# A change to a kernel

A Trainium2 kernel in raw Bass. Each change is traced through the code before it is run; then its result is given, and at the end why.

## The inputs

From the reference program:

~~~python
kernel_name = 'mk_flamingo_gated_d1_seqx_r4_ea1c3d'
~~~

The reference program's inputs, by name, type and shape:

~~~text
x: float32 [8, 256, 512]
ctx_2048: float32 [8, 256, 512]
g_xattn: float32 [1]
g_ffn: float32 [1]
L0_ffn_w1: float32 [2048, 512]
L0_ffn_b1: float32 [2048]
L0_ffn_w2: float32 [512, 2048]
L0_ffn_b2: float32 [512]
~~~

## The kernel

This version passes the check below. Parts that the changes do not touch are left out, as marked.

~~~python
from contextlib import ExitStack
import concourse.bass as bass
from concourse import mybir
F32 = mybir.dt.float32
BF16 = mybir.dt.bfloat16
F16 = mybir.dt.float16
ACT = mybir.ActivationFunctionType
ALU = mybir.AluOpType
AX = mybir.AxisListType
P = 128
B, S, D = 8, 256, 512
H, HD = 16, 32
INNER = 2048
NT = S // P
NC = D // P
NI = INNER // P
NN = INNER // 512
PAIRS = H // 2
GROUPS = H // 4
# ... lines 20 to 31 stand in the diff
EPS_RMS = 1e-6
EPS_Q = 1e-5
QMAX = 127.0
ROUND16 = 1536.0
class Batch:
    def __init__(self, n, half, parity):
        self.n, self.half, self.par = n, half, parity
def hold(eng, passed, sem, value):
    eng.wait_ge(sem, value)
    if not isinstance(value, int):
        eng.sem_inc(passed, 1)
class Chain:
    def __init__(self, eng, passed, sem):
        self.passed = passed
# ... lines 46 to 52 left out
    def hold(self):
        hold(self.eng, self.passed, self.sem, self.base + self.count)
    def link(self, ins):
        self.mark(ins)
        self.hold()
def pipeline(eng, step, chain=None):
    step(Batch(0, 0, 0), attn=True, ffn=False, prep=True)
    rounds = (B - 2) // 2
    before = chain.count if chain else 0
# ... lines 62 to 72 left out
def build(nc, x, ctxT, ctx, g_xattn, g_ffn, w1T, b1, w2T, b2, out):
    with ExitStack() as stack:
        def sb(name, shape, dt=F32):
            return stack.enter_context(nc.sbuf_tensor(name, shape, dt))
        def sem(name):
            return stack.enter_context(nc.semaphore(name))
        ident_f = sb("ident_f", [P, P])
        ident_b = sb("ident_b", [P, P], BF16)
        ident_h = sb("ident_h", [P, P], F16)
        ones_f = sb("ones_f", [P, P])
        mask = sb("mask", [P, P], BF16)
        minus_half = sb("minus_half", [P, 2])
# ... lines 85 to 90 left out
        b2_gated = sb("b2_gated", [P, D])
# ... lines 92 to 94 left out
        mag = sb("mag", [P, 2])
        w_scale = sb("w_scale", [P, 2])
        inv_w = sb("inv_w", [P, 1])
# ... lines 98 to 102 left out
        q_stack = [sb(f"q_stack{i}", [P, H, S], F16) for i in range(2)]
        exp_scale = [sb(f"exp_scale{i}", [P, 1]) for i in range(2)]
        x_mid = [sb(f"x_mid{i}", [P, NT, D]) for i in range(2)]
# ... lines 106 to 114 left out
        kh = sb("kh", [P, NC, S], F16)
        kl = sb("kl", [P, NC, S], F16)
        qh = sb("qh", [P, NC, S], F16)
        ql = sb("ql", [P, NC, S], F16)
        neg_max = sb("neg_max", [P, NT, H])
# ... lines 120 to 126 stand in the diff
        mv_y = sb("mv_y", [P, NT, 2])
        w_y = sb("w_y", [P, NT])
        gain_y = sb("gain_y", [P, NT])
        xc = sb("xc", [P, NT, D])
        amax_y = sb("amax_y", [P, NT])
        lim_y = sb("lim_y", [P, NT])
        inv_y = sb("inv_y", [P, NT])
        qs_y = sb("qs_y", [P, NT])
        dq_y = sb("dq_y", [P, NT])
        inv_dq = sb("inv_dq", [P, NT])
        rest_dq = sb("rest_dq", [P, NT])
        dq_parts = sb("dq_parts", [P, NT, 3, 3], BF16)
        dq_partsT = sb("dq_partsT", [BIAS, NT, P], BF16)
        y_int = sb("y_int", [P, NT, D], F16)
        yT = sb("yT", [P, NC, NT, P], F16)
        h = [sb(f"h{t}", [P, INNER]) for t in range(NT)]
        junk = sb("junk", [P, INNER], BF16)
        ssq = sb("ssq", [P, NT])
# ... lines 145 to 150 left out
        dq_h = sb("dq_h", [P, NT])
        h_int = [sb(f"h_int{t}", [P, INNER], F16) for t in range(NT)]
        hT = [sb(f"hT{t}", [P, NI, P], F16) for t in range(NT)]
        y_out = [sb(f"y_out{t}", [P, D]) for t in range(NT)]
# ... lines 155 to 161 stand in the diff
        dq_ps = ps_f[1][0:BIAS, 256:384].bitcast(BF16).rearrange("p (t q) -> p t q", q=P)
        o_group = ps_f[1][:, :].rearrange("p (t h e) -> p t h e", t=NT, e=2 * HD)
        consts_made = sem("consts_made")
        pick_made = sem("pick_made")
# ... lines 166 to 170 left out
        mag_added = sem("mag_added")
        mag_spread = sem("mag_spread")
        b1_split = sem("b1_split")
        b1_placed = sem("b1_placed")
        scales_made = sem("scales_made")
        b2_done = sem("b2_done")
# ... lines 177 to 188 left out
        qh_ready = sem("qh_ready")
        ql_ready = sem("ql_ready")
# ... lines 191 to 196 left out
        scores_used = sem("scores_used")
        max_split = sem("max_split")
        max_turned = sem("max_turned")
        max_ready = sem("max_ready")
        shifted_ready = sem("shifted_ready")
        exp_done = sem("exp_done")
        probs_ready = sem("probs_ready")
        pv_ready = sem("pv_ready")
        oT_ready = sem("oT_ready")
        o_ready = sem("o_ready")
        att_ready = sem("att_ready")
        mid_ready = sem("mid_ready")
        stats_y = sem("stats_y")
        gain_y_ready = sem("gain_y_ready")
        y_int_ready = sem("y_int_ready")
        lim_y_ready = sem("lim_y_ready")
        dq_split = sem("dq_split")
        bias_ready = sem("bias_ready")
        mid_gated = sem("mid_gated")
        y_turned = sem("y_turned")
        yT_ready = sem("yT_ready")
        up_ready = sem("up_ready")
        gelu_done = sem("gelu_done")
        ssq_done = sem("ssq_done")
# ... lines 221 to 226 left out
        passed = {e: sem(f"passed_{e}") for e in ("sp", "pool", "dve")}
# ... lines 228 to 237 left out
        def _(sp):
# ... lines 239 to 281 left out
            for part in range(1, 3):
                rows = slice(3 * part, 3 * part + 3)
# ... lines 284 to 294 left out
            def step(b, attn, ffn, prep):
                nxt = Batch(b.n + 1, b.half + b.par, 1 - b.par)
# ... lines 297 to 313 left out
        def _(pool):
# ... lines 315 to 330 left out
            pool.memset(ones_f[:], 1.0).then_inc(consts_made, 1)
            pool.memset(v_aug[:], 1.0).then_inc(consts_made, 1)
            order.link(pool.memset(minus_half[:], -0.5))
            def copy_v(b):
                hold(pool, passed['pool'], v_loaded, 16 * (b.n + 1))
                if isinstance(b.n, int) and b.n == 0:
                    pool.wait_ge(consts_made, 6)
                    hold(pool, passed['pool'], tanh_done, 1)
                else:
                    hold(pool, passed['pool'], pv_ready, PAIRS * b.n)
                pool.tensor_scalar(v_aug[:, :, :, 0:HD], v_in[:], tanhs[:, 0:1], 0.0,
                                   ALU.mult, ALU.add).then_inc(v_ready, 1)
            def norm1(n):
                hold(pool, passed['pool'], stats_q, n + 1)
                pool.tensor_tensor(rstd_q[:], var_q[:], minus_half[:], ALU.pow).then_inc(rstd_ready, 1)
            def reduce_k(n):
                hold(pool, passed['pool'], k_amax_ready, n + 1)
                pool.partition_all_reduce(k_top[:], k_amax[:], P,
                                          bass.bass_isa.ReduceOp.max).then_inc(k_top_ready, 1)
            def k_high(b):
                hold(pool, passed['pool'], k_scale_ready, b.n + 1)
                if not (isinstance(b.n, int) and b.n == 0):
                    hold(pool, passed['pool'], k_stacked[1 - b.par], STACKED * (b.half + b.par))
                pool.tensor_scalar(kh[:], kT[:], k_scale[:], 0.0, ALU.mult,
                                   ALU.add).then_inc(kh_ready, 1)
# ... lines 356 to 358 left out
            def rms_h(f, t):
# ... lines 360 to 366 left out
                order.link(pool.tensor_scalar(lim_h[:, at], lim_h[:, at], EPS_Q, None, ALU.max))
                order.link(pool.tensor_tensor(inv_h[:, at], lim_h[:, at], minus_one[:, 0:1], ALU.pow))
                order.link(pool.tensor_scalar(inv_h[:, at], inv_h[:, at], QMAX, 0.0, ALU.mult, ALU.add))
                order.link(pool.tensor_tensor(qs_h[:, at], gain_h[:, at], inv_h[:, at], ALU.mult))
                pool.tensor_scalar(dq_h[:, at], lim_h[:, at], w_scale[:, 1:2], 0.0, ALU.mult, ALU.add)
# ... lines 372 to 395 stand in the diff
                        diag = pT[p % 4][:, j, :].rearrange("p (s q) -> p s q", q=P)[:, 0::2, :]
                        last = pool.affine_select(out=diag, in_=diag, pattern=[[0, 2], [1, P]],
                                                  compare_op=ALU.is_ge, fill=0.0, base=0,
                                                  channel_multiplier=-1)
                    last.then_inc(probs_ready, 1)
                def add_residual(g):
                    hold(pool, passed['pool'], att_ready, GROUPS * n + g + 1)
                    if g == 0:
                        hold(pool, passed['pool'], x_loaded[b.par], 16 * (b.half + 1))
# ... lines 405 to 437 stand in the diff
        def _(act):
            act.wait_ge(small_loaded, 64)
            act.activation(tanhs[:], gates[:], ACT.Tanh).then_inc(tanh_done, 1)
            def q_high(b):
                for half in range(2):
                    act.wait_ge(q_turned, 2 * b.n + half + 1)
                    if half == 0 and not (isinstance(b.n, int) and b.n == 0):
                        act.wait_ge(q_stacked[1 - b.par], STACKED * (b.half + b.par))
                    act.activation(qh[:, 2 * half:2 * half + 2, :],
                                   ps_q[half][:],
                                   ACT.Copy).then_inc(qh_ready, 1)
            q_high(Batch(0, 0, 0))
            def step(b, attn, ffn, prep):
                n, f = b.n, b.n - 1
                def sign(piece):
                    act.wait_ge(w_loaded[piece % 2], 16 * (piece // 2 + 1))
# ... lines 454 to 504 stand in the diff
                            turn_h(t, half)
            pipeline(act, step)
# ... lines 507 to 520 stand in the diff
                        for t in range(NT):
                            last = pe.transpose(ps_q[half][:, k, t * P:(t + 1) * P],
                                                xn[:, t, c * P:(c + 1) * P], ident_f[:])
                    last.then_inc(q_turned, 1)
            def scores(b, p):
                n = b.n
# ... lines 527 to 540 stand in the diff
                    pe.matmul(s[:, P:CAUSAL], q[:, P:S], k[:, 0:S], start=False, stop=False,
                              skip_group_check=True)
                    for at in (0, S):
                        last = pe.matmul(s[:, at:at + P], ident_b[:], mask[:],
                                         start=False, stop=at == S, skip_group_check=True)
                last.then_inc(scores_ready, 1)
            def turn_max(b):
                pe.wait_ge(max_split, b.n + 1)
                for t in range(NT):
                    last = pe.transpose(maxT_ps[:, t * P:(t + 1) * P], max_hl[:, t, :], ident_h[:])
                last.then_inc(max_turned, 1)
            def shifted(b, p):
                n = b.n
                if p == 0:
# ... lines 555 to 564 stand in the diff
                last.then_inc(shifted_ready, 1)
            def times_v(b, p, prep):
                n = b.n
# ... lines 568 to 578 stand in the diff
                                         v_aug[:, k, 2 * p + j, :], pT[p % 4][:, j, keys],
                                         start=k == 0, stop=k == 1)
                last.then_inc(pv_ready, 1)
            def turn_back(b, p):
                n, g = b.n, p // 2
                pe.wait_ge(oT_ready, PAIRS * n + p + 1)
                if p % 2 == 0:
                    if g:
                        pe.wait_ge(att_ready, GROUPS * n + g)
                    elif not (isinstance(n, int) and n == 0):
# ... lines 589 to 595 stand in the diff
                pe.wait_ge(y_int_ready, NT * f + t + 1)
                if t == 0:
                    pe.wait_ge(y_done, NT * f + CREDIT)
                else:
                    pe.wait_ge(att_ready, GROUPS * (f + 1))
                    pe.wait_ge(dq_split, f + 1)
# ... lines 602 to 607 left out
                last.then_inc(y_turned, 1)
            def up(f, k):
                t, part = k // NN, k % NN
                if k == 0:
                    pe.wait_ge(yT_ready, NT * f + 1)
                elif k == 1:
                    pe.wait_ge(bias_ready, f + 1)
                else:
                    pe.wait_ge(gelu_done, NT * NN * f + k - 1)
# ... lines 617 to 620 left out
                if k == 0:
                    pe.wait_ge(bias_ready, f + 1)
                pe.matmul(ps_f[k % 2][:, :], dq_partsT[:, t, :], b1_parts[:, cols],
                          start=False, stop=True).then_inc(up_ready, 1)
            def turn_h(f, t, half):
                if half:
                    pe.wait_ge(hT_ready, 2 * (NT * f + t) + 1)
                else:
                    pe.wait_ge(h_int_ready, NT * f + t + 1)
                    if t == 0:
                        pe.wait_ge(gelu_done, NT * NN * (f + 1))
# ... lines 632 to 638 left out
            def down(f, t, chunks=range(NI)):
                if chunks[0] == 0:
                    pe.wait_ge(hT_ready, 2 * (NT * f + t) + 2)
                for i in chunks:
                    last = pe.matmul(ps_f[0][:, :], hT[t][:, i, :], w2_sign[:, i, :],
                                     start=i == 0, stop=i == NI - 1)
                if chunks[-1] == NI - 1:
                    last.then_inc(down_ready, 1)
# ... lines 647 to 706 stand in the diff
            order = Chain(dve, passed['dve'], dve_order)
            order.per_round = 2 * DVE_LINKS
            def stats1(n, half, par):
# ... lines 710 to 714 left out
            def stats1_sum(n):
# ... lines 716 to 719 left out
                dve.tensor_scalar(var_q[:], mv_q[:, :, 1], EPS_LN, None, ALU.add).then_inc(stats_q, 1)
            def norm1(n, par):
                dve.wait_ge(rstd_ready, n + 1)
                if not (isinstance(n, int) and n == 0):
                    dve.wait_ge(q_turned, 2 * n)
                for t in range(NT):
                    last = dve.tensor_scalar(xn[:, t, :], x_in[par][:, t, :], mv_q[:, t, 0:1],
                                             rstd_q[:, t:t + 1], ALU.subtract, ALU.mult)
                last.then_inc(xn_ready, 1)
            def q_low(b):
                for half in range(2):
                    dve.wait_ge(qh_ready, 2 * b.n + half + 1)
# ... lines 732 to 734 left out
                    dve.tensor_tensor(ql[:, two, :], ps_q[half][:],
                                      qh[:, two, :], ALU.subtract).then_inc(ql_ready, 1)
# ... lines 737 to 750 left out
            def k_scales(par):
# ... lines 752 to 755 left out
                dve.tensor_scalar(k_scale[:], k_scale[:], K_TOP, None,
                                  ALU.mult).then_inc(k_scale_ready, 1)
            def k_low(b):
# ... lines 759 to 761 left out
                dve.scalar_tensor_tensor(out=kl[:], in0=kT[:], scalar=k_scale[:], in1=kh[:],
                                         op0=ALU.mult, op1=ALU.subtract).then_inc(kl_ready, 1)
            def row_max(n, p):
# ... lines 765 to 776 stand in the diff
                order.mark(dve.tensor_copy(max_hl[:, :, 0:H], neg_max[:]))
                order.wait()
                dve.tensor_tensor(max_hl[:, :, H:2 * H], neg_max[:], max_hl[:, :, 0:H],
                                  ALU.subtract).then_inc(max_split, 1)
            def spread_max(n, par):
                dve.wait_ge(max_turned, n + 1)
                order.mark(dve.tensor_copy(maxT[PARTS * HD:P, :], maxT_ps))
                order.wait()
                for heads in (slice(0, 4), slice(4, H)):
                    dve.tensor_copy(q_stack[par][PARTS * HD:P, heads, :],
                                    maxT[PARTS * HD:P, None, :].to_broadcast((
                                        2 * H, heads.stop - heads.start, S))).then_inc(max_ready, 1)
            def scale_att(n, g):
                dve.wait_ge(o_ready, GROUPS * n + g + 1)
                order.mark(dve.reciprocal(inv_sum[:], o_group[:, :, :, HD]))
                order.wait()
                if not (isinstance(n, int) and n == 0):
                    dve.wait_ge(mid_ready, GROUPS * (n - 1) + g + 1)
                dve.tensor_tensor(
                    att[:, :, g * P:(g + 1) * P].rearrange("p t (h e) -> p t h e", e=HD),
                    o_group[:, :, :, 0:HD], inv_sum[:, :, :, None].to_broadcast((P, NT, 4, HD)),
                    ALU.mult).then_inc(att_ready, 1)
            def y_sums(n, par):
                dve.wait_ge(mid_ready, GROUPS * (n + 1))
                for t in range(NT):
                    order.mark(dve.bn_stats(bn_y[:, t, :], x_mid[par][:, t, :]))
            def y_stats():
                order.hold()
                for t in range(NT):
                    order.mark(dve.bn_aggr(mv_y[:, t, :], bn_y[:, t, :]))
            def y_centre(par):
                order.wait()
                dve.tensor_scalar(w_y[:], mv_y[:, :, 1], D * (1 + EPS_RMS), D * EPS_RMS * EPS_LN,
                                  ALU.mult, ALU.add).then_inc(stats_y, 1)
# ... lines 811 to 816 left out
            def y_limit(n):
                dve.wait_ge(gain_y_ready, n + 1)
# ... lines 819 to 825 left out
                dve.sem_inc(lim_y_ready, 1)
            def y_round(n):
# ... lines 828 to 832 left out
                if not (isinstance(n, int) and n == 0):
                    dve.wait_ge(y_turned, NT * n)
                for t in range(NT):
                    dve.tensor_scalar(y_int[:, t, :], xc[:, t, :], qs_y[:, t:t + 1], ROUND16,
                                      ALU.mult, ALU.add).then_inc(y_int_ready, 1)
            def largest_h(f, t):
                dve.wait_ge(gelu_done, NN * (NT * f + t + 1))
                dve.tensor_reduce(amax_h[:, t:t + 1], h[t][:], AX.X, ALU.max,
                                  apply_absolute_value=True).then_inc(amax_h_ready, 1)
            def finish(f, par, t):
                dve.wait_ge(down_ready, NT * f + t + 1)
                dve.wait_ge(mid_gated, f + 1)
                dve.wait_ge(out_stored[t], 16 * (f + CREDIT))
                dve.scalar_tensor_tensor(out=y_out[t][:], in0=ps_f[0][:, :], scalar=dq_h[:, t:t + 1],
                                         in1=x_mid[par][:, t, :], op0=ALU.mult,
                                         op1=ALU.add).then_inc(y_done, 1)
            def weights(pieces):
                for piece in pieces:
                    dve.wait_ge(w_loaded[piece % 2], 16 * (piece // 2 + 1))
                    dve.tensor_reduce(mag_part[:, piece // 4, piece % 4:piece % 4 + 1],
                                      h[piece % 2][:], AX.X, ALU.add,
                                      apply_absolute_value=True).then_inc(w_summed, 1)
            def add_weights():
                dve.wait_ge(w_summed, 8)
                dve.tensor_reduce(mag[:], mag_part[:], AX.X, ALU.add).then_inc(mag_added, 1)
                dve.tensor_scalar(b2_gated[:], b2_row[:], tanhs[:, 1:2], None,
                                  ALU.mult).then_inc(b2_done, 1)
            def weight_scales():
                dve.wait_ge(mag_spread, 1)
# ... lines 862 to 867 left out
                dve.tensor_scalar(w_scale[:, 1:2], w_scale[:, 1:2], tanhs[:, 1:2], None,
                                  ALU.mult).then_inc(scales_made, 1)
            def split_b1():
# ... lines 871 to 876 left out
                dve.tensor_tensor(b1_part[1], b1_rest[:], b1_part[0], ALU.subtract).then_inc(b1_split, 1)
# ... lines 878 to 881 left out
            norm1(0, 0)
            k_exponent(0)
            k_scales(0)
            q_low(Batch(0, 0, 0))
# ... lines 886 to 893 stand in the diff
                nxt = Batch(n + 1, b.half + b.par, other)
# ... lines 895 to 960 stand in the diff
def kernel(x, ctx_2048, g_xattn, g_ffn, L0_ffn_w1, L0_ffn_b1, L0_ffn_w2, L0_ffn_b2):
    import numpy as np
    import concourse.bacc as bacc
# ... lines 964 to 983 left out
~~~

## The check

Each version is built for the chip and then run in the instruction-level simulator with its race detector on. The run must end, and the outputs must be finite and agree with the reference within bounds. A version can fail by a data race, a semaphore race, a deadlock, NaN or inf, wrong values, a read of memory that it has not written, or a refusal by the build. The simulator fills memory that was never written with NaN and refuses most reads of bytes that still belong to an earlier tile. The race detector takes semaphore waits and drains, with what follows from them, as order. Queue order serves between TensorE's matmuls and transposes, except in the row-tile case below; on another engine it does not order a compute instruction's write after an earlier compute instruction's read, whatever the distance. It also counts as data races, when nothing orders them, two engines on one PSUM bank and 32-partition quadrant, reads included; two matmuls from different row tiles of one tiling mode into one bank and quadrant; and two Pool instructions in which different Q7 cores both read or both write the same 16 partitions, the cores being counted from each operand's start partition. A wait on an engine's compute instruction covers its earlier compute instructions. Most reads of SBUF or PSUM bytes last written under another tensor's name are refused, padding included.

## Change 1, to the kernel above

~~~diff
--- before.py
+++ after.py
@@ -20,12 +20,10 @@
 CAUSAL = P + S
 SCALE = float(HD) ** -0.5
 PARTS = 3
-EARLY = 4
 STACKED = 16 * 4 * PARTS
 K_TOP = 16.0
 TINY = 1e-30
 MASKED = -1.0e30
-TURN_H = {1: (0, 0), 2: (0, 1), 5: (1, 0), 6: (1, 1)}
 BIAS = 9
 CREDIT = 1
 EPS_LN = 1e-5
@@ -120,7 +118,7 @@
         max_hl = sb("max_hl", [P, NT, 2 * H], F16)
         maxT = sb("maxT", [P, S], F16)
         pT = [sb(f"pT{i}", [P, 2, CAUSAL]) for i in range(4)]
-        oT = [sb(f"oT{i}", [P, S]) for i in range(2)]
+        oT = [sb(f"oT{i}", [P, S]) for i in range(4)]
         inv_sum = sb("inv_sum", [P, NT, 4])
         att = sb("att", [P, NT, D])
         bn_y = sb("bn_y", [P, NT, 6])
@@ -155,7 +153,7 @@
         ps_s = [stack.enter_context(nc.psum_tensor(f"ps_s{i}", [P, 2, 512], F32)) for i in range(2)]
         ps_q = [stack.enter_context(nc.psum_tensor(f"ps_q{i}", [P, 2, S], F32)) for i in range(2)]
         ps_f = [stack.enter_context(nc.psum_tensor(f"ps_f{i}", [P, 512], F32)) for i in range(2)]
-        maxT_ps = ps_s[0][0:2 * H, 0, CAUSAL:512].bitcast(F16)
+        maxT_ps = ps_s[1][0:2 * H, 0, CAUSAL:512].bitcast(F16)
         mag_ps = ps_f[0][:, 0:2]
         b1_part = [h_int[i][0:BIAS].bitcast(BF16) for i in range(2)]
         ps_o = ps_f[1][:, :].rearrange("p (t e) -> p t e", t=NT)
@@ -372,24 +370,30 @@
             def round_h(f, t):
                 pool.tensor_scalar(h_int[t][:], h[t][:], qs_h[:, t:t + 1], ROUND16,
                                    ALU.mult, ALU.add).then_inc(h_int_ready, 1)
+            def scale_y(n):
+                hold(pool, passed['pool'], stats_y, n + 1)
+                pool.tensor_tensor(gain_y[:], w_y[:], minus_half[:], ALU.pow).then_inc(gain_y_ready, 1)
+                hold(pool, passed['pool'], lim_y_ready, n + 1)
+                order.link(pool.tensor_scalar(inv_dq[:], inv_y[:], inv_w[:], 0.0, ALU.mult, ALU.add))
+                def thrice(v):
+                    return v[:, :, None].to_broadcast((P, NT, 3))
+                order.link(pool.tensor_scalar(dq_parts[:, :, :, 0], thrice(inv_dq), 1.0, 0.0,
+                                              ALU.mult, ALU.add))
+                order.link(pool.tensor_tensor(rest_dq[:], inv_dq[:], dq_parts[:, :, 0, 0], ALU.subtract))
+                order.link(pool.tensor_scalar(dq_parts[:, :, :, 1], thrice(rest_dq), 1.0, 0.0,
+                                              ALU.mult, ALU.add))
+                pool.tensor_tensor(dq_parts[:, :, :, 2], thrice(rest_dq), dq_parts[:, :, :, 1],
+                                   ALU.subtract).then_inc(dq_split, 1)
+            def add_b2(f, par):
+                if isinstance(f, int) and f == 0:
+                    pool.wait_ge(b2_done, 1)
+                hold(pool, passed['pool'], y_int_ready, NT * (f + 1))
+                pool.tensor_tensor(x_mid[par][:], x_mid[par][:],
+                                   b2_gated[:, None, :].to_broadcast((P, NT, D)),
+                                   ALU.add).then_inc(mid_gated, 1)
             def step(b, attn, ffn, prep):
                 n, f = b.n, b.n - 1
                 nxt = Batch(n + 1, b.half + b.par, 1 - b.par)
-                if attn:
-                    copy_v(b)
-                if prep:
-                    reduce_k(n + 1)
-                    norm1(n + 1)
-                if prep:
-                    k_high(nxt)
-                if ffn:
-                    rms_h(f, 0)
-                    round_h(f, 0)
-                if ffn and not attn:
-                    rms_h(f, 1)
-                    round_h(f, 1)
-                if not attn:
-                    return
                 def mask_probs(p):
                     hold(pool, passed['pool'], exp_done, PAIRS * n + p + 1)
                     for j in range(2):
@@ -405,33 +409,32 @@
                     cols = slice(g * P, (g + 1) * P)
                     pool.tensor_tensor(x_mid[b.par][:, :, cols], x_in[b.par][:, :, cols],
                                        att[:, :, cols], ALU.add).then_inc(mid_ready, 1)
-                for p in range(PAIRS):
-                    mask_probs(p)
-                    if ffn and p == 1:
-                        rms_h(f, 1)
-                        round_h(f, 1)
-                    if p >= 3 and p % 2:
-                        add_residual((p - 3) // 2)
-                add_residual(GROUPS - 1)
-                hold(pool, passed['pool'], stats_y, n + 1)
-                pool.tensor_tensor(gain_y[:], w_y[:], minus_half[:], ALU.pow).then_inc(gain_y_ready, 1)
-                hold(pool, passed['pool'], lim_y_ready, n + 1)
-                order.link(pool.tensor_scalar(inv_dq[:], inv_y[:], inv_w[:], 0.0, ALU.mult, ALU.add))
-                def thrice(v):
-                    return v[:, :, None].to_broadcast((P, NT, 3))
-                order.link(pool.tensor_scalar(dq_parts[:, :, :, 0], thrice(inv_dq), 1.0, 0.0,
-                                              ALU.mult, ALU.add))
-                order.link(pool.tensor_tensor(rest_dq[:], inv_dq[:], dq_parts[:, :, 0, 0], ALU.subtract))
-                order.link(pool.tensor_scalar(dq_parts[:, :, :, 1], thrice(rest_dq), 1.0, 0.0,
-                                              ALU.mult, ALU.add))
-                pool.tensor_tensor(dq_parts[:, :, :, 2], thrice(rest_dq), dq_parts[:, :, :, 1],
-                                   ALU.subtract).then_inc(dq_split, 1)
-                if isinstance(n, int) and n == 0:
-                    hold(pool, passed['pool'], b2_done, 1)
-                hold(pool, passed['pool'], y_int_ready, NT * (n + 1))
-                pool.tensor_tensor(x_mid[b.par][:], x_mid[b.par][:],
-                                   b2_gated[:, None, :].to_broadcast((P, NT, D)),
-                                   ALU.add).then_inc(mid_gated, 1)
+                def round_tile(t):
+                    rms_h(f, t)
+                    round_h(f, t)
+                if attn:
+                    copy_v(b)
+                    for p in range(4):
+                        mask_probs(p)
+                if ffn:
+                    add_b2(f, 1 - b.par)
+                if prep:
+                    reduce_k(n + 1)
+                    norm1(n + 1)
+                    k_high(nxt)
+                if ffn:
+                    round_tile(0)
+                    round_tile(1)
+                if attn:
+                    mask_probs(4)
+                    add_residual(0)
+                    mask_probs(5)
+                    add_residual(1)
+                    mask_probs(6)
+                    mask_probs(7)
+                    add_residual(2)
+                    add_residual(3)
+                    scale_y(n)
             order.per_round = 2 * POOL_LINKS
             pipeline(pool, step, order)
         @block.scalar
@@ -454,51 +457,87 @@
                     dst = w1_sign[:, piece, :] if piece < 4 else \
                         w2_sign[:, 4 * (piece - 4):4 * (piece - 3), :].rearrange("p i n -> p (i n)")
                     act.activation(dst, h[piece % 2][:], ACT.Sign).then_inc(w_signed, 1)
-                if ffn:
-                    for t in range(NT):
-                        act.wait_ge(y_turned, NT * f + t + 1)
-                        act.activation(yT[:, :, t, :], ps_f[t][:, 0:256].bitcast(F16)
-                                       .rearrange("p (c q) -> p c q", q=P), ACT.Copy,
-                                       bias=-ROUND16).then_inc(yT_ready, 1)
-                    act.activation(dq_partsT[:], dq_ps, ACT.Copy).then_inc(bias_ready, 1)
-                    for t in range(NT):
-                        for part in range(NN):
-                            act.wait_ge(up_ready, NN * (NT * f + t) + part + 1)
-                            act.activation(h[t][:, part * 512:(part + 1) * 512],
-                                           ps_f[part % 2][:, :], ACT.Gelu,
-                                           scale=dq_y[:, t:t + 1]).then_inc(gelu_done, 1)
-                        act.wait_ge(gelu_done, NN * (NT * f + t + 1))
-                        act.activation(junk[:], h[t][:], ACT.Square,
-                                       accum_out=ssq[:, t:t + 1]).then_inc(ssq_done, 1)
-                if prep:
-                    q_high(Batch(n + 1, b.half + b.par, 1 - b.par))
+                def turn_y(t):
+                    act.wait_ge(y_turned, NT * f + t + 1)
+                    act.activation(yT[:, :, t, :], ps_f[t][:, 0:256].bitcast(F16)
+                                   .rearrange("p (c q) -> p c q", q=P), ACT.Copy,
+                                   bias=-ROUND16).then_inc(yT_ready, 1)
+                def gelu(k):
+                    t, part = k // NN, k % NN
+                    act.wait_ge(up_ready, NT * NN * f + k + 1)
+                    act.activation(h[t][:, part * 512:(part + 1) * 512], ps_f[k % 2][:, :], ACT.Gelu,
+                                   scale=dq_y[:, t:t + 1]).then_inc(gelu_done, 1)
+                def square(t):
+                    act.wait_ge(gelu_done, NN * (NT * f + t + 1))
+                    act.activation(junk[:], h[t][:], ACT.Square,
+                                   accum_out=ssq[:, t:t + 1]).then_inc(ssq_done, 1)
+                def exp(p):
+                    act.wait_ge(shifted_ready, PAIRS * n + p + 1)
+                    if p >= 4:
+                        act.wait_ge(pv_ready, PAIRS * n + p - 3)
+                    elif not (isinstance(n, int) and n == 0):
+                        act.wait_ge(pv_ready, PAIRS * (n - 1) + p + 5)
+                    act.activation(pT[p % 4][:], ps_s[0][:, :, 0:CAUSAL], ACT.Exp,
+                                   scale=exp_scale[b.par][:]).then_inc(exp_done, 1)
                 def keep_oT(p):
                     act.wait_ge(pv_ready, PAIRS * n + p + 1)
-                    if p >= 2:
-                        act.wait_ge(o_ready, GROUPS * n + (p - 2) // 2 + 1)
-                    act.activation(oT[p % 2][:], ps_q[p % 2][:, 0, :], ACT.Copy).then_inc(oT_ready, 1)
+                    if p >= 4:
+                        act.wait_ge(o_ready, GROUPS * n + (p - 4) // 2 + 1)
+                    elif not (isinstance(n, int) and n == 0):
+                        act.wait_ge(o_ready, GROUPS * (n - 1) + p // 2 + 3)
+                    act.activation(oT[p % 4][:], ps_q[p % 2][:, 0, :], ACT.Copy).then_inc(oT_ready, 1)
                 def turn_h(t, half):
                     act.wait_ge(h_turned, 2 * (NT * f + t) + half + 1)
                     act.activation(hT[t][:, 8 * half:8 * half + 8, :],
                                    ps_f[0][:, :].bitcast(F16).rearrange("p (i q) -> p i q", q=P),
                                    ACT.Copy, bias=-ROUND16).then_inc(hT_ready, 1)
                 if attn:
-                    for p in range(PAIRS):
-                        if p >= 3:
-                            keep_oT(p - 3)
-                        act.wait_ge(shifted_ready, PAIRS * n + p + 1)
-                        if p >= 4:
-                            act.wait_ge(pv_ready, PAIRS * n + p - 3)
-                        elif not (isinstance(n, int) and n == 0):
-                            act.wait_ge(pv_ready, PAIRS * (n - 1) + p + 5)
-                        act.activation(pT[p % 4][:], ps_s[p % 2][:, :, 0:CAUSAL], ACT.Exp,
-                                       scale=exp_scale[b.par][:]).then_inc(exp_done, 1)
-                        if not ffn:
-                            sign(p)
-                        elif p in TURN_H:
-                            turn_h(*TURN_H[p])
-                    for p in range(PAIRS - 3, PAIRS):
-                        keep_oT(p)
+                    exp(0)
+                    exp(1)
+                    keep_oT(0)
+                    exp(2)
+                    keep_oT(1)
+                    exp(3)
+                    keep_oT(2)
+                if ffn:
+                    for t in range(NT):
+                        turn_y(t)
+                    act.activation(dq_partsT[:], dq_ps, ACT.Copy).then_inc(bias_ready, 1)
+                if not ffn:
+                    sign(0)
+                    sign(1)
+                if attn:
+                    keep_oT(3)
+                if ffn:
+                    for k in range(4):
+                        gelu(k)
+                    square(0)
+                    gelu(4)
+                if prep:
+                    q_high(Batch(n + 1, b.half + b.par, 1 - b.par))
+                if ffn:
+                    for k in range(5, 8):
+                        gelu(k)
+                    square(1)
+                if attn:
+                    exp(4)
+                    if ffn:
+                        turn_h(0, 0)
+                        turn_h(0, 1)
+                    exp(5)
+                    keep_oT(4)
+                    exp(6)
+                    keep_oT(5)
+                    if ffn:
+                        turn_h(1, 0)
+                    exp(7)
+                    keep_oT(6)
+                    if ffn:
+                        turn_h(1, 1)
+                    keep_oT(7)
+                    if not ffn:
+                        for piece in range(2, 8):
+                            sign(piece)
                 else:
                     for t in range(NT):
                         for half in range(2):
@@ -507,14 +546,10 @@
         @block.tensor
         def _(pe):
             pe.wait_ge(consts_made, 6)
-            def turn_q(b, ffn):
+            def turn_q(b):
                 pe.wait_ge(xn_ready, b.n + 1)
                 if not (isinstance(b.n, int) and b.n == 0):
-                    if ffn:
-                        pe.wait_ge(oT_ready, PAIRS * (b.n - 1))
-                    else:
-                        pe.wait_ge(ql_ready, 2 * b.n)
-                        pe.wait_ge(qh_ready, 2 * b.n)
+                    pe.wait_ge(oT_ready, PAIRS * (b.n - 1) + 4)
                 for half in range(2):
                     for k in range(2):
                         c = 2 * half + k
@@ -527,14 +562,13 @@
                 if p == 0:
                     pe.wait_ge(k_stacked[b.par], STACKED * (b.half + 1))
                     pe.wait_ge(q_stacked[b.par], STACKED * (b.half + 1))
-                if p < 2:
-                    if not (isinstance(n, int) and n == 0):
-                        pe.wait_ge(exp_done, PAIRS * (n - 1) + p + 7)
-                else:
-                    pe.wait_ge(scores_used, PAIRS * n + p - 1)
+                if p:
+                    pe.wait_ge(scores_used, PAIRS * n + p)
+                elif not (isinstance(n, int) and n == 0):
+                    pe.wait_ge(max_ready, 2 * n - 1)
                 rows = slice(0, PARTS * HD)
                 for j in range(2):
-                    s, q, k = ps_s[p % 2][:, j, :], q_stack[b.par][rows, 2 * p + j], \
+                    s, q, k = ps_s[1][:, j, :], q_stack[b.par][rows, 2 * p + j], \
                         k_stack[b.par][rows, 2 * p + j]
                     pe.matmul(s[:, 0:P], q[:, 0:P], k[:, 0:P], start=True, stop=False,
                               skip_group_check=True)
@@ -555,10 +589,10 @@
                     pe.wait_ge(max_ready, 2 * n + 1)
                 elif p == 2:
                     pe.wait_ge(max_ready, 2 * n + 2)
-                if p >= 2:
-                    pe.wait_ge(exp_done, PAIRS * n + p - 1)
+                if p or not (isinstance(n, int) and n == 0):
+                    pe.wait_ge(exp_done, PAIRS * n + p)
                 for j in range(2):
-                    s, q, k = ps_s[p % 2][:, j, :], q_stack[b.par][:, 2 * p + j], \
+                    s, q, k = ps_s[0][:, j, :], q_stack[b.par][:, 2 * p + j], \
                         k_stack[b.par][:, 2 * p + j]
                     pe.matmul(s[:, 0:S], k[:, 0:P], q[:, 0:S], start=True, stop=True)
                     last = pe.matmul(s[:, S:CAUSAL], k[:, P:S], q[:, P:S], start=True, stop=True)
@@ -568,11 +602,14 @@
                 pe.wait_ge(probs_ready, PAIRS * n + p + 1)
                 if p == 0:
                     pe.wait_ge(v_ready, n + 1)
-                if p >= 2:
+                if p in (4, 5) and prep:
+                    pe.wait_ge(ql_ready, 2 * (n + 1) + p - 3)
+                    pe.wait_ge(qh_ready, 2 * (n + 1) + p - 3)
+                elif p >= 2 or not (isinstance(n, int) and n == 0):
                     pe.wait_ge(oT_ready, PAIRS * n + p - 1)
-                elif prep:
-                    pe.wait_ge(ql_ready, 2 * (n + 1) + p + 1)
-                    pe.wait_ge(qh_ready, 2 * (n + 1) + p + 1)
+                else:
+                    pe.wait_ge(ql_ready, p + 1)
+                    pe.wait_ge(qh_ready, p + 1)
                 for k, keys, queries in ((0, slice(0, S), slice(0, S)), (1, slice(S, CAUSAL), slice(P, S))):
                     for j in range(2):
                         last = pe.matmul(ps_q[p % 2][2 * HD * j:2 * HD * (j + 1), 0, queries],
@@ -589,7 +626,7 @@
                         pe.wait_ge(gelu_done, NT * NN * n)
                 for t in range(NT):
                     last = pe.transpose(ps_o[:, t, (p % 2) * P:(p % 2) * P + P],
-                                        oT[p % 2][:, t * P:(t + 1) * P], ident_f[:])
+                                        oT[p % 4][:, t * P:(t + 1) * P], ident_f[:])
                 if p % 2:
                     last.then_inc(o_ready, 1)
             def turn_y(f, t):
@@ -647,60 +684,97 @@
             def step(b, attn, ffn, prep):
                 n, f = b.n, b.n - 1
                 nxt = Batch(n + 1, b.half + b.par, 1 - b.par)
+                if attn:
+                    shifted(b, 0)
+                    shifted(b, 1)
+                    times_v(b, 0, prep)
+                    shifted(b, 2)
+                    times_v(b, 1, prep)
+                    shifted(b, 3)
+                    times_v(b, 2, prep)
+                    shifted(b, 4)
                 if ffn:
                     for t in range(NT):
                         turn_y(f, t)
-                for k in range(8):
-                    if attn and k + EARLY < PAIRS:
-                        scores(b, k + EARLY)
-                    if ffn:
+                    up(f, 0)
+                if attn:
+                    times_v(b, 3, prep)
+                if ffn:
+                    for k in range(1, 5):
                         up(f, k)
-                    if prep and k == 4:
-                        turn_q(nxt, ffn)
+                if prep:
+                    turn_q(nxt)
+                if ffn:
+                    for k in range(5, 8):
+                        up(f, k)
                 if attn:
-                    turn_max(b)
-                    for p in range(PAIRS):
-                        shifted(b, p)
-                        if p >= 2:
-                            times_v(b, p - 2, prep)
-                        if p >= 3:
-                            turn_back(b, p - 3)
-                        if ffn and p in TURN_H:
-                            turn_h(f, *TURN_H[p])
-                        if ffn and p == 3:
-                            down(f, 0)
-                    times_v(b, PAIRS - 2, prep)
-                    turn_back(b, PAIRS - 3)
+                    turn_back(b, 0)
+                    turn_back(b, 1)
+                    if ffn:
+                        turn_h(f, 0, 0)
+                    times_v(b, 4, prep)
+                    if ffn:
+                        turn_h(f, 0, 1)
+                    shifted(b, 5)
                     if prep:
                         scores(nxt, 0)
-                    times_v(b, PAIRS - 1, prep)
-                    turn_back(b, PAIRS - 2)
+                    turn_back(b, 2)
+                    turn_back(b, 3)
                     if prep:
                         scores(nxt, 1)
-                    if ffn:
-                        down(f, 1, range(4))
-                    turn_back(b, PAIRS - 1)
-                    if ffn:
-                        down(f, 1, range(4, NI))
-                    if not ffn:
-                        pe.wait_ge(mag_added, 1)
-                        pe.matmul(mag_ps, ones_f[:], mag[:], start=True,
-                                  stop=True).then_inc(mag_spread, 1)
-                        pe.wait_ge(scales_made, 1)
-                    if prep:
-                        for p in range(2, EARLY):
-                            scores(nxt, p)
+                    times_v(b, 5, prep)
+                    shifted(b, 6)
+                    if ffn:
+                        down(f, 0, range(8))
+                    if prep:
+                        scores(nxt, 2)
+                    if ffn:
+                        down(f, 0, range(8, NI))
+                    turn_back(b, 4)
+                    times_v(b, 6, prep)
+                    shifted(b, 7)
+                    if prep:
+                        scores(nxt, 3)
+                    turn_back(b, 5)
+                    if ffn:
+                        turn_h(f, 1, 0)
+                    times_v(b, 7, prep)
+                    if ffn:
+                        turn_h(f, 1, 1)
+                    turn_back(b, 6)
+                    if prep:
+                        scores(nxt, 4)
+                    turn_back(b, 7)
+                    if prep:
+                        scores(nxt, 5)
+                    if ffn:
+                        down(f, 1, range(5))
+                    if prep:
+                        scores(nxt, 6)
+                    if ffn:
+                        down(f, 1, range(5, 10))
+                    if prep:
+                        scores(nxt, 7)
+                    if ffn:
+                        down(f, 1, range(10, NI))
+                    if prep:
+                        turn_max(nxt)
                 else:
                     for t in range(NT):
                         for half in range(2):
                             turn_h(f, t, half)
                         down(f, t)
                 if not ffn:
+                    pe.wait_ge(mag_added, 1)
+                    pe.matmul(mag_ps, ones_f[:], mag[:], start=True,
+                              stop=True).then_inc(mag_spread, 1)
+                    pe.wait_ge(scales_made, 1)
                     pe.wait_ge(w_signed, 8)
                     pe.wait_ge(b1_placed, 32)
-            turn_q(Batch(0, 0, 0), False)
-            for p in range(EARLY):
+            turn_q(Batch(0, 0, 0))
+            for p in range(PAIRS):
                 scores(Batch(0, 0, 0), p)
+            turn_max(Batch(0, 0, 0))
             pipeline(pe, step)
         @block.vector
         def _(dve):
@@ -765,12 +839,12 @@
                 dve.wait_ge(scores_ready, PAIRS * n + p + 1)
                 if p == 0 and not (isinstance(n, int) and n == 0):
                     dve.wait_ge(max_split, n)
-                s = ps_s[p % 2]
+                s = ps_s[1]
                 for t, cols in ((0, slice(0, P)), (1, slice(P, CAUSAL))):
                     last = dve.tensor_reduce(neg_max[:, t, 2 * p:2 * p + 2], s[:, :, cols], AX.X,
                                              ALU.max, negate=True)
                 last.then_inc(scores_used, 1)
-            def split_max(n, par):
+            def split_max(n):
                 dve.wait_ge(scores_used, PAIRS * (n + 1))
                 if not (isinstance(n, int) and n == 0):
                     dve.wait_ge(max_turned, n)
@@ -886,8 +960,10 @@
             k_low(Batch(0, 0, 0))
             dve.wait_ge(tanh_done, 1)
             split_b1()
-            for p in range(EARLY):
+            for p in range(PAIRS):
                 row_max(0, p)
+            split_max(0)
+            spread_max(0, 0)
             def step(b, attn, ffn, prep):
                 n, f = b.n, b.n - 1
                 other = 1 - b.par
@@ -895,66 +971,57 @@
                 if prep:
                     k_largest(n + 1)
                     stats1(n + 1, nxt.half, other)
-                if attn:
-                    row_max(n, 4)
-                if prep:
                     stats1_sum(n + 1)
-                if attn:
-                    row_max(n, 5)
-                if prep:
                     k_exponent(n + 1)
-                if attn:
-                    row_max(n, 6)
-                if prep:
                     norm1(n + 1, other)
                     k_scales(other)
-                if attn:
-                    row_max(n, 7)
-                    split_max(n, b.par)
+                if not ffn:
+                    weights((0, 1))
+                if ffn:
+                    largest_h(f, 0)
                 if prep:
                     k_low(nxt)
-                if attn:
-                    spread_max(n, b.par)
-                if prep:
                     q_low(nxt)
-                if not ffn:
-                    weights((0, 1))
-                if ffn:
-                    largest_h(f, 0)
+                if ffn:
                     largest_h(f, 1)
                 if attn:
                     scale_att(n, 0)
-                    if not ffn:
-                        weights((2, 3))
+                    if prep:
+                        row_max(n + 1, 0)
+                    scale_att(n, 1)
+                    if prep:
+                        row_max(n + 1, 1)
+                        row_max(n + 1, 2)
                 if ffn:
                     finish(f, other, 0)
                 if attn:
-                    scale_att(n, 1)
+                    if prep:
+                        row_max(n + 1, 3)
+                    scale_att(n, 2)
+                    if prep:
+                        row_max(n + 1, 4)
+                    scale_att(n, 3)
+                    if prep:
+                        row_max(n + 1, 5)
+                    y_sums(n, b.par)
+                    if prep:
+                        row_max(n + 1, 6)
+                    y_stats()
+                    y_centre(b.par)
+                    if prep:
+                        row_max(n + 1, 7)
+                        split_max(n + 1)
+                    y_limit(n)
                     if not ffn:
-                        weights((4, 5))
-                    scale_att(n, 2)
-                    if prep:
-                        row_max(n + 1, 0)
-                    scale_att(n, 3)
-                    if not ffn:
-                        weights((6, 7))
+                        spread_max(n + 1, other)
+                        weights(range(2, 8))
                         add_weights()
                         weight_scales()
-                    if prep:
-                        row_max(n + 1, 1)
-                    y_sums(n, b.par)
-                    if ffn:
-                        finish(f, other, 1)
-                    y_stats()
-                    if prep:
-                        row_max(n + 1, 2)
-                    y_centre(b.par)
-                    if prep:
-                        row_max(n + 1, 3)
-                    y_limit(n)
                     y_round(n)
-                elif ffn:
+                if ffn:
                     finish(f, other, 1)
+                if prep and ffn:
+                    spread_max(n + 1, other)
             pipeline(dve, step, order)
 DVE_LINKS = 25
 POOL_LINKS = 18
~~~

### Trace

1. Hunks in order.
 - Constants: `EARLY` and `TURN_H` are removed.
 - SBUF and PSUM: `oT` grows from 2 to 4 tiles of [P, S] fp32. `maxT_ps` moves from `ps_s[0]` to `ps_s[1]`.
 - Pool: `scale_y` and `add_b2` become functions. `add_b2(f)` moves one step later and the step is reordered. The `b2_done` wait is written without the `passed` increment.
 - ACT: the order is rewritten. `exp` reads only `ps_s[0]`, and `oT[p % 4]` gets new `o_ready` waits.
 - PE: `scores` writes only `ps_s[1]` and `shifted` only `ps_s[0]`. `turn_q` waits on `oT_ready`, scores run one batch ahead, and the `mag_ps` matmul moves after `turn_max(nxt)`.
 - DVE: all row maxima are one batch ahead. Weight sums, `add_weights` and `weight_scales` move behind `y_limit(n)`.

2. Space. Two more `oT` tiles cost 2 × 256 × 4 = 2048 bytes per partition. The full total cannot be formed from the printed lines, and the growth is small.

3. `ps_s[1]`: can scores overwrite bytes that are still needed?
 - For p = 1 the wait is `scores_used >= 8n+1`, which is row_max 0 done; for p = 7 it is 8n+7.
 - At p = 0 of batch 1 the wait is `max_ready >= 1`. That increment comes from `spread_max(0)` after its copy of `maxT_ps` out of the bank.
 - `turn_max` waits `max_split`, which DVE issues behind `scores_used >= 8(n+1)`.
 - So PE writes and DVE reads of these banks alternate. This closes.

4. `ps_s[0]`: `shifted(b, p)` waits `exp_done >= 8n+p`, so the previous exp has drained the two banks. For n = 0, p = 0 nothing earlier used them. The exp waits `shifted_ready >= 8n+p+1`. This closes.

5. `ps_q`: can `turn_q(nxt)` clobber a PV output?
 - For batch 1 it waits `oT_ready >= 4`, so pairs 0 to 3 of batch 0 have been copied out.
 - `times_v(0, 4)` waits `ql_ready >= 3` and `qh_ready >= 3`, and p = 5 waits 4, so each half is consumed before reuse.
 - p = 6 waits `oT_ready >= 5`. In batch 1, p = 0 waits `8+0-1 = 7`, which is `keep_oT(6)` on the same half.
 - This closes.

6. `oT[p % 4]`: at p = 4, ACT waits `o_ready >= 4n+1`, the group holding pairs 0 and 1. At p = 6 it waits 4n+2. At n = 1, p = 0 it waits `0+0+3 = 3`, the group of pairs 4 and 5, which is the last reader of slot 0. This closes.

7. A cycle in a middle step?
 - PE issues `shifted(4)` after `exp_done >= 8n+4`, and ACT issues exp(3) before its gelus.
 - `turn_q` waits four copies; `keep_oT(3)` precedes gelu(0), and PE puts `times_v(3)` before `up(1)`.
 - `largest_h(1)` needs all eight gelus. `q_low` comes first on DVE, and PE's `turn_q` stands before `up(5)`.
 - Pool rounds both tiles before `mask_probs(4)`. They need the two `square` results, which ACT issues before exp(4).
 - `finish(f, 0)` stands after row_max 2, and PE issues `scores(nxt, 2)` inside `down(f, 0)`.
 - No cycle shows.

8. The step for batch 0 (`attn`, `prep`, not `ffn`).
 - DVE's tail is now `y_limit(n)`, `spread_max(n + 1, other)`, `weights(range(2, 8))`, `add_weights()`, `weight_scales()`, `y_round(n)`.
 - PE reaches `turn_max(nxt)` first, which feeds `spread_max`, and only then waits `mag_added`. The `mag_spread` wait in `weight_scales` is met after that.
 - No cycle here either.

9. What did the old position of `weight_scales()` provide?
 - Before the change, DVE ran `weight_scales()` before `y_limit(0)`, which ends in `dve.sem_inc(lim_y_ready, 1)`. A wait on `lim_y_ready >= 1` therefore lay behind the weight scales.
 - Pool's `scale_y(0)` runs `hold(pool, passed['pool'], lim_y_ready, n + 1)` and then `pool.tensor_scalar(inv_dq[:], inv_y[:], inv_w[:], ...)`.
 - No wait on `scales_made` stands between them.

10. Who writes `inv_w`, and when?
 - The defining line falls in left-out text. It is the inverse weight scale, so it depends on `mag`, which `add_weights` forms after all eight sums.
 - The spread sum lands in `mag_ps`, in PSUM, which the Trainium skill says GpSimd cannot touch. The printed consumer of `mag_spread` is DVE's `weight_scales`.
 - In the new order `add_weights` itself comes after `y_limit(0)`, so no valid `inv_w` can exist when `lim_y_ready` reaches 1.

11. Could another wait delay Pool until then?
 - Before the read of `inv_w` in `scale_y(0)`, Pool's waits include those on probabilities, `att_ready`, `stats_y` and `lim_y_ready`. All are reached without the weights.
 - The wait on `b2_done` is written only in `add_b2`, which is not called before the next step.
 - After `lim_y_ready`, DVE must still do the spread copies and six 2048-wide reductions, with two loads' alternation, and then wait for a PE matmul. Pool goes straight to its read.
 - So the read comes first in any practical timing, and the SBUF bytes of `inv_w` have had no writer. They hold the NaN fill, and the product `inv_dq` would be NaN.

12. The same pair also lacks order in the other direction. The Trainium skill describes engines as synchronising only through semaphores. DVE's later write of `inv_w` waits on `mag_spread` from PE, which waited on `mag_added`; neither follows Pool's read. A race report is the second face of the same fault.

13. Remaining place: `w_scale` for `y_round` and for `rms_h` in step 1. `y_round(0)` follows `weight_scales` and begins with `order.wait()`, and `rms_h` is a step later, behind Pool's hold on `y_int_ready` in `add_b2`. These two hold.

14. Weighing. PSUM reuse and engine order trace clean. Moving `weight_scales` behind `y_limit(0)` removes the order that Pool's read of `inv_w` had. The read precedes the write, so the unwritten read is met before the conflicting write. The forecast is a stop on a read of never-written memory, with NaN or a data race as the other names it could take.

Verdict before the run: it reads memory that it has not written, or goes out of bounds (chance of passing: 6 in 100).

### Result

The version read memory that it had not written, or went out of bounds.

~~~text
RuntimeError: Attempt to read data for sbuf tensor inv_w (id: 24) accessed memory that's uninitialized
~~~

## Trying a fix

Steps 9 to 11 found this fault: the uninitialized read of `inv_w` is Pool's in `scale_y(0)`. A repair must hold batch 0's read until `scales_made` reaches 1; a wait before it supplies that and keeps the new DVE order.

~~~diff
--- before.py
+++ after.py
@@ -375,4 +375,6 @@
                 pool.tensor_tensor(gain_y[:], w_y[:], minus_half[:], ALU.pow).then_inc(gain_y_ready, 1)
                 hold(pool, passed['pool'], lim_y_ready, n + 1)
+                if isinstance(n, int) and n == 0:
+                    pool.wait_ge(scales_made, 1)
                 order.link(pool.tensor_scalar(inv_dq[:], inv_y[:], inv_w[:], 0.0, ALU.mult, ALU.add))
                 def thrice(v):
~~~

`scales_made` follows the likely write of `inv_w` in `weight_scales`, and covers the later `rms_h` read of `w_scale`. Pool has masked every pair and added every residual by then, so the path through `mag_added` and `mag_spread` needs nothing further from it. The literal wait leaves `passed` and the link counts alone. The remaining risk is a fault in later batches that the early stop hid; a pass is more likely than not. Chance of passing: 72 in 100.

The patched version passed the check.

The run confirms that the wait on `scales_made` orders Pool's read behind its write and that no hidden second fault shows under this check; the patched version was not run on a chip. The forecast's likely write in `weight_scales` rests on left-out lines. The patch cures the fault and keeps the new DVE order. It gives up a read that had no valid value. The wait could also stand directly before the `lim_y_ready` hold, which was not run, but not before the increment of `gain_y_ready`: `y_limit(0)` waits for that one, and DVE reaches `weight_scales()` only behind it.

## Why change 1 failed

The deciding rule is that a read after another engine's write needs a semaphore wait behind that write. It comes from the check and from the Trainium skill (Architecture), by which engines synchronize only through semaphores. Before the change DVE's queue put the weight scales ahead of the increment that Pool already awaited. A run on a chip would be harmed too: Pool would take old bytes as the scale.

The trace in hindsight. The forecast was right, by the true cause. Steps 9 to 11 decided it. One sentence of step 11 is false: "All are reached without the weights." DVE runs `weights((0, 1))` before `scale_att(n, 0)`, and ACT runs `sign(0)` and `sign(1)` before `exp(4)`, so `att_ready` and the later probabilities do stand behind the first two weight pieces. Step 1 passes over the same two pieces, which do not move behind `y_limit(n)`. It also lists the `b2_done` wait without the `passed` increment among the changes, but `hold` adds no increment for the literal 1, so that wait had none before either. The forecast is not touched, since none of those waits needs `add_weights()` or `weight_scales()`. Recounted: 2048 bytes for two `oT` tiles; `turn_q` at 4, `times_v` at 3, 4, 5 and 7; `o_ready` at 3 for batch 1, pair 0; six 2048-wide reductions left, and the small one in `add_weights()`.

Step 10 placed the `inv_w` write from left-out lines; the passing run of the patched version, whose new wait is on `scales_made`, supports it. Step 11 judged the read first by timing; the message confirms it. The unordered later write in step 12 was not reported in the failing run; in the patched version the new wait orders that pair. The patched version also bears out steps 3 to 8 under this check.

To carry over. When a one-time computation moves later on its engine, list every other engine's reader of its results and find which semaphore wait ordered them; a wait on a neighbouring value, such as `lim_y_ready` here, may have carried that order only through the old queue position.
